# A change to a kernel

A Trainium2 kernel in Tile for eight cores. Each change is traced through the code before it is run; then its result is given, and at the end why.

## The inputs

From the reference program:

~~~python
kernel_name = 'mk_seq_postln_d1_jaxref_r8_41ce86'
_drawn_inputs = setup_float32
def setup_float32(seed: int=0):
    np.random.seed(seed)
    _w = jnp.asarray
    def _L0_attn_setup():
        import jax, jax.numpy as jnp
        import numpy as np
        HEADS = 16
        DIM_HEAD = 64
        B, T, C = (4, 256, 128)
        def apply_rope(x):
            d = x.shape[-1]
            seq_len = x.shape[1]
            inv_freq = 1.0 / 10000.0 ** (jnp.arange(0, d, 2, dtype=jnp.float32) / d)
            pos = jnp.arange(seq_len, dtype=jnp.float32)
            ang = pos[:, None] * inv_freq[None, :]
            sin = jnp.sin(ang)[None]
            cos = jnp.cos(ang)[None]
            x1, x2 = (x[..., 0::2], x[..., 1::2])
            rot = jnp.stack([x1 * cos - x2 * sin, x1 * sin + x2 * cos], axis=-1)
            return rot.reshape(x.shape)
        key = jax.random.key(0)
        ks = jax.random.split(key, 6)
        inner = HEADS * DIM_HEAD
        w = 0.02
        return {'x': jax.random.normal(ks[0], (B, T, C), dtype=jnp.float32), 'Wq': jax.random.normal(ks[1], (C, inner), dtype=jnp.float32) * w, 'Wk': jax.random.normal(ks[2], (C, inner), dtype=jnp.float32) * w, 'Wv': jax.random.normal(ks[3], (C, inner), dtype=jnp.float32) * w, 'Wo': jax.random.normal(ks[4], (inner, C), dtype=jnp.float32) * w, 'bo': jnp.zeros((C,), dtype=jnp.float32)}
    _L0_attn_in = _L0_attn_setup()
    def _L0_ffn_setup():
        import jax, jax.numpy as jnp
        import numpy as np
        B, S, H, E, K, I = (4, 256, 128, 8, 2, 512)
        GATE_EPS = 1e-06
        LN_EPS = 1e-05
        key = jax.random.key(0)
        k0, k1, k2, k3 = jax.random.split(key, 4)
        x = jax.random.normal(k0, (B, S, H), jnp.float32)
        gate_w = jax.random.normal(k1, (E, H), jnp.float32) * np.float32(np.sqrt(2.0 / (H + E)))
        expert_bias = jnp.zeros((E,), jnp.float32)
        w_up = jax.random.normal(k2, (E, I, H), jnp.float32) * np.float32(np.sqrt(2.0 / (H + I)))
        w_down = jax.random.normal(k3, (E, H, I), jnp.float32) * np.float32(np.sqrt(2.0 / (H + I)))
        return {'x': x, 'gate_w': gate_w, 'expert_bias': expert_bias, 'w_up': w_up, 'w_down': w_down}
    _L0_ffn_in = _L0_ffn_setup()
    _d = {'L0_attn_x': _L0_attn_in['x'], 'L0_attn_Wq': _L0_attn_in['Wq'], 'L0_attn_Wk': _L0_attn_in['Wk'], 'L0_attn_Wv': _L0_attn_in['Wv'], 'L0_attn_Wo': _L0_attn_in['Wo'], 'L0_attn_bo': _L0_attn_in['bo'], 'L0_ffn_gate_w': _L0_ffn_in['gate_w'], 'L0_ffn_expert_bias': _L0_ffn_in['expert_bias'], 'L0_ffn_w_up': _L0_ffn_in['w_up'], 'L0_ffn_w_down': _L0_ffn_in['w_down']}
    _x0 = _d['L0_attn_x']
    _d['L0_attn_x'] = jax.random.normal(jax.random.fold_in(jax.random.key(0), 1), (8, 512, 128), dtype=_x0.dtype)
    del _x0
    return _d
def setup_float32(seed=0):
    import zlib
    import numpy as np
    out = dict(_drawn_inputs(seed))
    spreads = {'L0_attn_bo': (0.0, 0.1), 'L0_ffn_expert_bias': (0.0, 0.1)}
    factors = {'L0_attn_Wq': 8.0, 'L0_attn_Wk': 8.0}
    for name, (base, spread) in spreads.items():
        noise = np.random.default_rng([zlib.crc32(name.encode()), seed]).standard_normal(out[name].shape)
        drawn = base * np.exp(spread * noise) if base else spread * noise
        out[name] = jnp.asarray(drawn.astype(out[name].dtype))
    for name, factor in factors.items():
        out[name] = (out[name] * factor).astype(out[name].dtype)
    return out
def setup_inputs():
    return {k: jnp.asarray(v).astype(jnp.bfloat16) for k, v in setup_float32(0).items()}
~~~

## The kernel

This version passes the check below.

~~~python
import ml_dtypes
import numpy as np
from concourse import bass, mybir
BF = mybir.dt.bfloat16
F32 = mybir.dt.float32
ACT = mybir.ActivationFunctionType
OP = mybir.AluOpType
ALL = [list(range(8))]
ET = mybir.EngineType
COMPUTE = (ET.PE, ET.Activation, ET.DVE, ET.Pool)
def input_shard_spec():
    s = ("core_a", "core_b", "hbm")
    return {
        "L0_attn_x": (s, None, None),
        "L0_ffn_w_up": (s, None, None),
        "L0_ffn_w_down": (s, None, None),
    }
def kernel(tc, ins, outs):
    nc = tc.nc
    T, C, H, D, E, I = 512, 128, 16, 64, 8, 512
    out = outs[0]
    NWARM = 9
    f = np.arange(32, dtype=np.float64)
    ang = np.arange(T, dtype=np.float64)[None, :] * (1.0 / 10000.0 ** (2 * f / D))[:, None]
    co = np.tile(np.repeat(np.cos(ang), 2, axis=0), (2, 1))
    si = np.tile(np.repeat(np.sin(ang), 2, axis=0) * np.tile([[-1.0], [1.0]], (32, 1)), (2, 1))
    tab = np.concatenate([co, si], axis=1)
    tab_d = nc.inline_tensor(tab.astype(ml_dtypes.bfloat16), name="rope_tab")
    id_d = nc.inline_tensor(np.eye(128, dtype=np.float32), name="ident")
    idb_d = nc.inline_tensor(np.eye(128).astype(ml_dtypes.bfloat16), name="identb")
    with (
        tc.sbuf_pool(name="const", bufs=1) as cp,
        tc.sbuf_pool(name="work", bufs=4) as wp,
        tc.psum_pool(name="ps_s", bufs=2) as pss,
        tc.psum_pool(name="ps_w", bufs=4) as psw,
        tc.manual_schedule(engines=set(COMPUTE)),
    ):
        x_t = cp.tile([128, 2, 2, C], BF, name="x_t")
        nc.sync.dma_start(out=x_t[:], in_=ins["L0_attn_x"][0].rearrange("(a p n) d -> p a n d", a=2, n=2))
        idb = cp.tile([128, 128], BF, name="idb")
        nc.scalar.dma_start(out=idb[:], in_=idb_d[:, :])
        wq = cp.tile([128, 1024], BF, name="wq")
        wk = cp.tile([128, 1024], BF, name="wk")
        wv = cp.tile([128, 1024], BF, name="wv")
        cs = cp.tile([128, 2, T], BF, name="cs")
        nc.sync.dma_start(out=wq[:, 0:256], in_=ins["L0_attn_Wq"][:, 0:256])
        nc.scalar.dma_start(out=cs[:], in_=tab_d[:, :].rearrange("p (a t) -> p a t", a=2))
        nc.sync.dma_start(out=wk[:, 0:256], in_=ins["L0_attn_Wk"][:, 0:256])
        nc.sync.dma_start(out=wq[:, 256:1024], in_=ins["L0_attn_Wq"][:, 256:1024])
        nc.sync.dma_start(out=wk[:, 256:1024], in_=ins["L0_attn_Wk"][:, 256:1024])
        nc.sync.dma_start(out=wv[:], in_=ins["L0_attn_Wv"][:, :])
        wu_n = cp.tile([128, 4, 128], BF, name="wu_n")
        nc.sync.dma_start(out=wu_n[:], in_=ins["L0_ffn_w_up"][0].rearrange("(p c) h -> p c h", c=4))
        wd_n = cp.tile([128, 512], BF, name="wd_n")
        nc.sync.dma_start(out=wd_n[:], in_=ins["L0_ffn_w_down"][0])
        wo = cp.tile([128, 8, C], BF, name="wo")
        nc.sync.dma_start(out=wo[:], in_=ins["L0_attn_Wo"][:, :].rearrange("(g p) c -> p g c", p=128))
        gw = cp.tile([8, 128], BF, name="gw")
        nc.sync.dma_start(out=gw[:], in_=ins["L0_ffn_gate_w"][:, :])
        bo_b = cp.tile([128, C], BF, name="bo_b")
        nc.sync.dma_start(out=bo_b[:], in_=ins["L0_attn_bo"][:].partition_broadcast(128))
        eb_b = cp.tile([128, E], BF, name="eb_b")
        nc.sync.dma_start(out=eb_b[:], in_=ins["L0_ffn_expert_bias"][:].partition_broadcast(128))
        idf = cp.tile([128, 128], F32, name="idf")
        nc.sync.dma_start(out=idf[:], in_=id_d[:, :])
        nc.scalar.preload_act_table(ACT.Exp)
        vA = cp.tile([128, 4, H, D + 1], BF, name="vA")
        nc.gpsimd.memset(vA[:, :, :, D : D + 1], 1.0)
        mhalf = cp.tile([128, 2], F32, name="mhalf")
        nc.gpsimd.memset(mhalf[:], -0.5)
        wqs = cp.tile([128, 1024], BF, name="wqs")
        wks = cp.tile([128, 1024], BF, name="wks")
        def swap(copy, w, ws, lo, hi):
            copy(
                ws[:, lo:hi].rearrange("c (f two) -> c f two", two=2),
                w[:, lo:hi].rearrange("c (f two) -> c f two", two=2)[:, :, ::-1],
            )
        swap(nc.scalar.copy, wq, wqs, 0, 256)
        swap(nc.vector.tensor_copy, wk, wks, 0, 256)
        for lo in (256, 640):
            swap(nc.gpsimd.tensor_copy, wq, wqs, lo, lo + 384)
            swap(nc.gpsimd.tensor_copy, wk, wks, lo, lo + 384)
        warm = cp.tile([128, 512], BF, name="warm")
        nc.vector.memset(warm[:], 0.0)
        warm_ps = psw.tile([128, 512], F32, name="w")
        for i in range(NWARM):
            nc.tensor.matmul(warm_ps[:], warm[:, 0:128], warm[:])
        xT = cp.tile([128, T], BF, name="xT")
        for a in range(2):
            xT_ps = psw.tile([128, 2, 128], BF, name="w")
            for n in range(2):
                nc.tensor.transpose(xT_ps[:, n, :], x_t[:, a, n, :], idb[:])
            (nc.scalar.copy if a else nc.vector.tensor_copy)(
                xT[:, a * 256 : a * 256 + 256].rearrange("c (p n) -> c p n", n=2), xT_ps[:].rearrange("c n p -> c p n")
            )
        mine = cp.tile([128, 1024], BF, name="mine")
        every = cp.tile([128, 8, 1024], BF, name="every")
        def turn_weights():
            wu_ps = psw.tile([128, 1024], BF, name="w")
            for c in range(4):
                nc.tensor.transpose(wu_ps[:, c * 128 : (c + 1) * 128], wu_n[:, c, :], idb[:])
            wdv = wd_n[:].rearrange("h (p c) -> h c p", c=4)
            for c in range(4):
                nc.tensor.transpose(wu_ps[:, 512 + c * 128 : 512 + (c + 1) * 128], wdv[:, c, :], idb[:])
            nc.vector.tensor_copy(mine[:], wu_ps[:])
            with tc.collective(replica_groups=ALL, shared_outs=[every[:]], sems=1) as cc:
                (recv,) = cc.sems
                inc = cc.remote_dma_broadcast_einops(every[:], mine[:], remote_sem=recv, repeat="R p f -> S p R f")
                cc.wait_inc(recv, inc, acquire=[every[:]])
        gwT = cp.tile([128, 8], F32, name="gwT")
        xb = cp.tile([128, 4, C], F32, name="xb")
        def small_prep():
            gw_ps = psw.tile([128, 8], BF, name="w")
            nc.tensor.transpose(gw_ps[:], gw[:], idb[:8, :8])
            nc.vector.tensor_copy(gwT[:], gw_ps[:])
            nc.gpsimd.tensor_add(
                xb[:], x_t[:].rearrange("p a n d -> p (a n) d"), bo_b[:].unsqueeze(1).to_broadcast([128, 4, C])
            )
        def make_v(c, n):
            v_ps = psw.tile([128, 512], F32, name="w")
            nc.tensor.matmul(v_ps[:], xT[:, c * 128 : (c + 1) * 128], wv[:, n * 512 : (n + 1) * 512])
            yield
            nc.scalar.copy(vA[:, c, n * 8 : n * 8 + 8, 0:D], v_ps[:].rearrange("p (h d) -> p h d", d=D))
        rot = {(nm, g): cp.tile([128, T], BF, name=f"{nm}{g}") for nm in "qk" for g in range(8)}
        def make_rot(nm, g, hf, via_act, pool_add):
            w, ws = (wq, wqs) if nm == "q" else (wk, wks)
            ts = slice(hf * 256, hf * 256 + 256)
            ps = psw.tile([128, 2, 256], F32, name="w")
            wg = w[:, g * 128 : (g + 1) * 128]
            nc.tensor.matmul(ps[:, 0, :], wg, xT[:, ts])
            nc.tensor.matmul(ps[:, 1, :], ws[:, g * 128 : (g + 1) * 128], xT[:, ts])
            src = ps
            if via_act:
                yield
                src = wp.tile([128, 2, 256], BF, name="rs")
                nc.scalar.copy(src[:], ps[:])
            yield
            m = wp.tile([128, 2, 256], BF, name="rm")
            nc.vector.tensor_mul(m[:], src[:], cs[:, :, ts])
            (nc.gpsimd if pool_add else nc.vector).tensor_add(rot[nm, g][:, ts], m[:, 0, :], m[:, 1, :])
        PT = {}
        def off(kb, c):
            if c < 2:
                return c * 128 if kb == 0 else 256
            base = {0: 384, 1: 640, 2: 896, 3: 1152}[kb]
            return base + (0 if kb == 3 else (c - 2) * 128)
        regions = [
            (0, 384, [(0, 0, 256), (1, 128, 256)]),
            (384, 512, [(0, 256, 512), (1, 256, 512)]),
            (896, 384, [(2, 256, 512), (3, 384, 512)]),
        ]
        def scores(g, rg):
            q, k = rot["q", g], rot["k", g]
            base, width, parts = regions[rg]
            s_ps = pss.tile([128, 2, 512], F32, name="s")
            o = 0
            for kb, q0, q1 in parts:
                for j in range(2):
                    r0 = 64 * j
                    nc.tensor.matmul(
                        s_ps[:, j, o : o + q1 - q0],
                        k[r0 : r0 + 64, kb * 128 : (kb + 1) * 128],
                        q[r0 : r0 + 64, q0:q1],
                        tile_position=(r0, 0),
                    )
                o += q1 - q0
            dst = PT[g][:, :, base : base + width]
            nc.scalar.activation(dst, s_ps[:, :, 0:width], ACT.Exp, scale=0.125)
            if rg != 1:
                dg = PT[g][:, :, base : base + 384].rearrange("p h (b q) -> p h b q", q=128)[:, :, 0:3:2, :]
                nc.gpsimd.affine_select(
                    dg, dg, pattern=[[0, 2], [0, 2], [1, 128]], compare_op=OP.is_ge, fill=0.0, base=0, channel_multiplier=-1
                )
        OT = cp.tile([128, 8, T], BF, name="OT")
        rz_all = cp.tile([128, 4, H], F32, name="rz_all")
        def attend(g, c, on):
            o_ps = psw.tile([128, 4, 65], F32, name="w")
            for j in range(4):
                for kb in range(c + 1):
                    o = off(kb, c)
                    nc.tensor.matmul(
                        o_ps[:, j, :], PT[2 * g + j // 2][:, j % 2, o : o + 128], vA[:, kb, g * 4 + j, :], start=(kb == 0), stop=(kb == c)
                    )
            yield
            rz = rz_all[:, c, g * 4 : g * 4 + 4].unsqueeze(2)
            nc.vector.reciprocal(rz, o_ps[:, :, 64:65])
            nc.vector.tensor_mul(on[:, c % 2], o_ps[:, :, 0:64], rz.to_broadcast([128, 4, D]))
        def turn_out(g, hf, on):
            t_ps = psw.tile([128, 2, 2, 128], BF, name="w")
            for n in range(2):
                for i in range(2):
                    nc.tensor.transpose(
                        t_ps[:, i, n, :], on[:, n, 2 * i : 2 * i + 2, :].rearrange("p j d -> p (j d)"), idb[:]
                    )
            yield
            nc.vector.tensor_copy(
                OT[:, g * 2 : g * 2 + 2, hf * 256 : hf * 256 + 256], t_ps[:].rearrange("p i n q -> p i (n q)")
            )
        def run(it):
            for _ in it:
                pass
        def layernorm_stats(y, tag):
            st = wp.tile([128, 2, 6], F32, name=f"st{tag}")
            mv = wp.tile([128, 2, 2], F32, name=f"mv{tag}")
            for n in range(2):
                nc.vector.bn_stats(st[:, n, :], y[:, n, :])
                nc.vector.bn_aggr(mv[:, n, :], st[:, n, :])
            ve = wp.tile([128, 2], F32, name=f"ve{tag}")
            nc.vector.tensor_scalar(ve[:], mv[:, :, 1], 1e-5, None, op0=OP.add)
            rs = wp.tile([128, 2], F32, name=f"rs{tag}")
            nc.gpsimd.tensor_tensor(rs[:], ve[:], mhalf[:], OP.pow)
            return mv, rs
        x1 = cp.tile([128, 4, C], F32, name="x1")
        x1Tb = cp.tile([128, T], BF, name="x1Tb")
        gate = cp.tile([128, 4, E], F32, name="gate")
        def post_attn(hf, turn_copy=nc.vector.tensor_copy):
            hs = slice(hf * 256, hf * 256 + 256)
            y_ps = psw.tile([128, 2, C], F32, name="w")
            otv = OT[:, :, hs].rearrange("p i (q n) -> p i n q", n=2)
            for n in range(2):
                for i in range(8):
                    nc.tensor.matmul(y_ps[:, n, :], otv[:, i, n, :], wo[:, i, :], start=(i == 0), stop=(i == 7))
            yield
            y = wp.tile([128, 2, C], F32, name="y")
            nc.vector.tensor_add(y[:], y_ps[:], xb[:, hf * 2 : hf * 2 + 2, :])
            mv, rs = layernorm_stats(y, "a")
            yield
            for n in range(2):
                nc.vector.tensor_scalar(
                    x1[:, hf * 2 + n, :], y[:, n, :], mv[:, n, 0:1], rs[:, n : n + 1], op0=OP.subtract, op1=OP.mult
                )
            yield
            xt_ps = psw.tile([128, 256], F32, name="w")
            for n in range(2):
                nc.tensor.transpose(xt_ps[:, n * 128 : (n + 1) * 128], x1[:, hf * 2 + n, :], idf[:])
            yield
            x1Tf = wp.tile([128, 256], F32, name="x1Tf")
            turn_copy(x1Tb[:, hs], xt_ps[:])
            nc.vector.tensor_copy(x1Tf[:], xt_ps[:])
            yield
            l_ps = psw.tile([128, 2, E], F32, name="w")
            for n in range(2):
                nc.tensor.matmul(l_ps[:, n, :], x1Tf[:, n * 128 : (n + 1) * 128], gwT[:])
            yield
            L = wp.tile([128, 2, E], F32, name="L")
            nc.vector.tensor_add(L[:], l_ps[:], eb_b[:].unsqueeze(1).to_broadcast([128, 2, E]))
            m8 = wp.tile([128, 2, 8], F32, name="m8")
            for n in range(2):
                nc.vector.max(m8[:, n, :], L[:, n, :])
            dl = wp.tile([128, 2, E], F32, name="dl")
            nc.vector.tensor_sub(dl[:], L[:], m8[:, :, 0:1].to_broadcast([128, 2, E]))
            mk = wp.tile([128, 2, E], F32, name="mk")
            nc.vector.tensor_tensor(mk[:], L[:], m8[:, :, 1:2].to_broadcast([128, 2, E]), OP.is_ge)
            yield
            th = wp.tile([128, 2, E], F32, name="th")
            nc.scalar.activation(th[:], dl[:], ACT.Tanh, scale=0.5)
            yield
            om = wp.tile([128, 2, E], F32, name="om")
            nc.vector.tensor_scalar(om[:], th[:], -1.0, 1.0, op0=OP.mult, op1=OP.add)
            nc.vector.reciprocal(om[:], om[:])
            ex = wp.tile([128, 2, E], F32, name="ex")
            nc.vector.scalar_tensor_tensor(ex[:], th[:], 1.0, om[:], op0=OP.add, op1=OP.mult)
            em = wp.tile([128, 2, E], F32, name="em")
            nc.vector.tensor_mul(em[:], ex[:], mk[:])
            zs = wp.tile([128, 2, 2], F32, name="zs")
            nc.vector.reduce_sum(zs[:, :, 0:1], ex[:], axis=mybir.AxisListType.X)
            nc.vector.reduce_sum(zs[:, :, 1:2], em[:], axis=mybir.AxisListType.X)
            dn = wp.tile([128, 2, 1], F32, name="dn")
            nc.vector.scalar_tensor_tensor(dn[:], zs[:, :, 0:1], 1e-6, zs[:, :, 1:2], op0=OP.mult, op1=OP.add)
            nc.vector.reciprocal(dn[:], dn[:])
            nc.vector.tensor_mul(gate[:, hf * 2 : hf * 2 + 2, :], em[:], dn[:].to_broadcast([128, 2, E]))
        accs = [cp.tile([128, 2, C], F32, name=f"acc{hf}") for hf in range(2)]
        def ffn_up(hf, e, hT=None):
            u_ps = pss.tile([128, 4, 256], F32, name="s")
            for ic in range(4):
                nc.tensor.matmul(
                    u_ps[:, ic, :], every[:, e, ic * 128 : (ic + 1) * 128], x1Tb[:, hf * 256 : hf * 256 + 256]
                )
            if hT is None:
                hT = wp.tile([128, 4, 256], BF, name="hT")
            nc.scalar.activation(hT[:], u_ps[:], ACT.Gelu)
            return hT
        def ffn_down(hf, e, hT):
            a = accs[hf]
            d_ps = psw.tile([128, 2, C], F32, name="w")
            for n in range(2):
                for ic in range(4):
                    nc.tensor.matmul(
                        d_ps[:, n, :],
                        hT[:, ic, n * 128 : (n + 1) * 128],
                        every[:, e, 512 + ic * 128 : 512 + (ic + 1) * 128],
                        start=(ic == 0),
                        stop=(ic == 3),
                    )
            for n in range(2):
                gt = gate[:, hf * 2 + n, e : e + 1]
                if e == 0:
                    nc.vector.tensor_scalar(a[:, n, :], d_ps[:, n, :], gt, None, op0=OP.mult)
                else:
                    nc.vector.scalar_tensor_tensor(a[:, n, :], d_ps[:, n, :], gt, a[:, n, :], op0=OP.mult, op1=OP.add)
        ones = cp.tile([128, 1], BF, name="ones")
        nc.gpsimd.memset(ones[:], 1.0)
        flag = cp.tile([1, 1], mybir.dt.int32, name="flag")
        def check_sums():
            lo = cp.tile([128, 64], BF, name="lo")
            rza = rz_all[:].rearrange("p c h -> p (c h)")
            nc.vector.tensor_scalar(lo[:], rza, 1e-20, None, op0=OP.is_ge)
            ok = cp.tile([128, 64], BF, name="ok")
            nc.vector.scalar_tensor_tensor(ok[:], rza, 1e20, lo[:], op0=OP.is_le, op1=OP.mult)
            n_ps = psw.tile([1, 64], F32, name="w")
            nc.tensor.matmul(n_ps[:], ones[:], ok[:])
            nok = cp.tile([1, 1], F32, name="nok")
            nc.vector.reduce_sum(nok[:], n_ps[:], axis=mybir.AxisListType.X)
            nc.vector.tensor_copy(flag[:], nok[:])
        def exact_attention():
            for g in range(8):
                for c in range(4):
                    n = (c + 1) * 128
                    s_ps = pss.tile([128, 2, 512], F32, name="s")
                    for j in range(2):
                        r0 = 64 * j
                        nc.tensor.matmul(
                            s_ps[:, j, 0:n],
                            rot["q", g][r0 : r0 + 64, c * 128 : (c + 1) * 128],
                            rot["k", g][r0 : r0 + 64, 0:n],
                            tile_position=(r0, 0),
                        )
                    sf = wp.tile([128, 2, 512], F32, name="fs")
                    nc.vector.tensor_copy(sf[:, :, 0:n], s_ps[:, :, 0:n])
                    dg = sf[:, :, n - 128 : n]
                    nc.gpsimd.affine_select(
                        dg, dg, pattern=[[0, 2], [-1, 128]], compare_op=OP.is_ge, fill=-3e38, base=0, channel_multiplier=1
                    )
                    mx = wp.tile([128, 2], F32, name="fm")
                    nc.vector.reduce_max(mx[:], sf[:, :, 0:n], axis=mybir.AxisListType.X)
                    nc.vector.tensor_scalar(mx[:], mx[:], -0.125, None, op0=OP.mult)
                    pb = wp.tile([128, 2, 512], BF, name="fp")
                    for j in range(2):
                        nc.scalar.activation(pb[:, j, 0:n], sf[:, j, 0:n], ACT.Exp, scale=0.125, bias=mx[:, j : j + 1])
                    t_ps = psw.tile([128, 4, 2, 128], BF, name="w")
                    for kb in range(c + 1):
                        for j in range(2):
                            nc.tensor.transpose(t_ps[:, kb, j, :], pb[:, j, kb * 128 : (kb + 1) * 128], idb[:])
                    for kb in range(c + 1):
                        o = off(kb, c)
                        nc.scalar.copy(PT[g][:, :, o : o + 128], t_ps[:, kb, :, :])
            for g in range(4):
                for hf in range(2):
                    on = wp.tile([128, 2, 4, D], BF, name="on")
                    for n in range(2):
                        run(attend(g, hf * 2 + n, on))
                    run(turn_out(g, hf, on))
        def final(hf, a):
            mv, rs = layernorm_stats(a, "b")
            yield
            z = wp.tile([128, 2, C], F32, name="z")
            for n in range(2):
                nc.vector.tensor_scalar(z[:, n, :], a[:, n, :], mv[:, n, 0:1], rs[:, n : n + 1], op0=OP.subtract, op1=OP.mult)
            nc.vector.scalar_tensor_tensor(z[:], x1[:, hf * 2 : hf * 2 + 2, :], 2.0, z[:], op0=OP.mult, op1=OP.add)
            mv, rs = layernorm_stats(z, "c")
            yield
            fin = wp.tile([128, 2, C], BF, name="fin")
            for n in range(2):
                nc.vector.tensor_scalar(
                    fin[:, n, :], z[:, n, :], mv[:, n, 0:1], rs[:, n : n + 1], op0=OP.subtract, op1=OP.mult
                )
            gath = cp.tile([128, 8, 256], BF, name=f"gath{hf}")
            with tc.collective(replica_groups=ALL, shared_outs=[gath[:]], sems=1) as cc:
                (recv,) = cc.sems
                inc = cc.remote_dma_broadcast_einops(
                    gath[:], fin[:].rearrange("p c d -> p (c d)"), remote_sem=recv, repeat="R p f -> S p R f"
                )
                cc.wait_inc(recv, inc, acquire=[gath[:]])
            nc.sync.dma_start(
                out=out[:, hf * 256 : hf * 256 + 256, :].rearrange("b (p n) d -> p b (n d)", n=2), in_=gath[:]
            )
        for g in range(8):
            PT[g] = cp.tile([128, 2, 1280], BF, name=f"PT{g}")
        UNITS = [(g, 0) for g in range(8)] + [(g, 1) for g in range(8)]
        def rope(t, nm):
            if t >= 16:
                return iter(())
            g, hf = UNITS[t]
            if nm == "q":
                return make_rot("q", g, hf, False, hf == 1)
            return make_rot("k", g, hf, hf == 0, True)
        ons = {}
        def pv(t):
            q, n = divmod(t, 2)
            if n == 0:
                ons[q] = wp.tile([128, 2, 4, D], BF, name="on")
            return attend(q % 4, (q // 4) * 2 + n, ons[q])
        def tout(q):
            return turn_out(q % 4, q // 4, ons.pop(q))
        def gstep(it, n=1):
            for _ in range(n):
                next(it, None)
        start = [rope(t, nm) for t in range(2) for nm in "qk"]
        while start:
            start = [it for it in start if next(it, 0) is None]
        vs = {0: (0, 0), 1: (1, 0), 3: (0, 1), 4: (1, 1), 6: (2, 0), 7: (3, 0), 9: (2, 1), 10: (3, 1)}
        pa0, pa1 = post_attn(0), post_attn(1)
        prev_pv = iter(())
        for t in range(16):
            g, hf = UNITS[t]
            rk, rq = rope(t + 2, "k"), rope(t + 2, "q")
            gstep(rk)
            if t + 2 < 8:
                gstep(rk)
            run(prev_pv)
            gstep(rk)
            scores(g, 0 if hf == 0 else 1)
            gstep(rq, 2)
            if hf:
                scores(g, 2)
            if t >= 2:
                prev_pv = pv(t - 2)
                gstep(prev_pv)
            if t >= 4 and t % 2 == 0:
                run(tout((t - 4) // 2))
            if t in vs:
                run(make_v(*vs[t]))
            if t == 2:
                turn_weights()
            if t == 5:
                small_prep()
            if t == 10:
                gstep(pa0)
            if t > 10:
                gstep(pa0, 2)
        h = ffn_up(0, 0)
        run(prev_pv)
        p = pv(14)
        gstep(p)
        t6 = tout(6)
        gstep(t6)
        h2 = ffn_up(0, 1)
        run(p)
        p = pv(15)
        gstep(p)
        run(t6)
        ffn_down(0, 0, h)
        h = ffn_up(0, 2)
        run(p)
        run(tout(7))
        check_sums()
        ffn_down(0, 1, h2)
        gstep(pa1, 2)
        prev = (0, 2)
        fins = iter(())
        for hf, e in [(0, e) for e in range(3, 8)] + [(1, e) for e in range(8)]:
            h2 = ffn_up(hf, e)
            if (hf, e) == (0, 5):
                n_ok = nc.values_load(flag[:], engines=COMPUTE, min_val=0, max_val=8192)
            ffn_down(*prev, h)
            if hf == 0:
                gstep(pa1, 2)
            if prev == (0, 6):
                run(pa1)
                with tc.If(n_ok < 8192, preferred_fallthrough_block=False):
                    exact_attention()
                    for half in range(2):
                        run(post_attn(half, nc.scalar.copy))
                    for e2 in range(7):
                        ffn_down(0, e2, ffn_up(0, e2))
                    ffn_up(0, 7, h2)
            if prev == (0, 7):
                fins = final(0, accs[0])
            gstep(fins)
            prev, h = (hf, e), h2
        ffn_down(*prev, h)
        run(final(1, accs[1]))
~~~

## The check

Each version is built for the chip and then run in the instruction-level simulator with its race detector on. The run must end, and the outputs must be finite and agree with the reference within bounds. A version can fail by a data race, a semaphore race, a deadlock, NaN or inf, wrong values, a read of memory that it has not written, or a refusal by the build. The simulator fills memory that was never written with NaN and refuses most reads of bytes that still belong to an earlier tile. Tile gives a tile its slot at its first write; tiles of one tag take their slots in the order in which the code first writes them, while other ready work may be reordered; a deadlock over slots is found when the kernel is built. The race detector takes semaphore waits and drains, with what follows from them, as order. Queue order serves between TensorE's matmuls and transposes, except in the row-tile case below; on another engine it does not order a compute instruction's write after an earlier compute instruction's read, whatever the distance. It also counts as data races, when nothing orders them, two engines on one PSUM bank and 32-partition quadrant, reads included; two matmuls from different row tiles of one tiling mode into one bank and quadrant; and two Pool instructions in which different Q7 cores both read or both write the same 16 partitions, the cores being counted from each operand's start partition. A wait on an engine's compute instruction covers its earlier compute instructions. Most reads of SBUF or PSUM bytes last written under another tensor's name are refused, padding included.

## Change 1, to the kernel above

~~~diff
--- before.py
+++ after.py
@@ -307,6 +307,7 @@
             nc.vector.tensor_scalar(lo[:], rza, 1e-20, None, op0=OP.is_ge)
             ok = cp.tile([128, 64], BF, name="ok")
             nc.vector.scalar_tensor_tensor(ok[:], rza, 1e20, lo[:], op0=OP.is_le, op1=OP.mult)
+            yield
             n_ps = psw.tile([1, 64], F32, name="w")
             nc.tensor.matmul(n_ps[:], ones[:], ok[:])
             nok = cp.tile([1, 1], F32, name="nok")
@@ -333,7 +334,7 @@
                     )
                     mx = wp.tile([128, 2], F32, name="fm")
                     nc.vector.reduce_max(mx[:], sf[:, :, 0:n], axis=mybir.AxisListType.X)
-                    nc.vector.tensor_scalar(mx[:], mx[:], -0.125, None, op0=OP.mult)
+                    nc.gpsimd.tensor_scalar(mx[:], mx[:], -0.125, None, op0=OP.mult)
                     pb = wp.tile([128, 2, 512], BF, name="fp")
                     for j in range(2):
                         nc.scalar.activation(pb[:, j, 0:n], sf[:, j, 0:n], ACT.Exp, scale=0.125, bias=mx[:, j : j + 1])
@@ -350,7 +351,9 @@
                     for n in range(2):
                         run(attend(g, hf * 2 + n, on))
                     run(turn_out(g, hf, on))
-        def final(hf, a):
+        fins = [cp.tile([128, 2, C], BF, name=f"fin{hf}") for hf in range(2)]
+        def final(hf):
+            a = accs[hf]
             mv, rs = layernorm_stats(a, "b")
             yield
             z = wp.tile([128, 2, C], F32, name="z")
@@ -359,16 +362,17 @@
             nc.vector.scalar_tensor_tensor(z[:], x1[:, hf * 2 : hf * 2 + 2, :], 2.0, z[:], op0=OP.mult, op1=OP.add)
             mv, rs = layernorm_stats(z, "c")
             yield
-            fin = wp.tile([128, 2, C], BF, name="fin")
+            fin = fins[hf]
             for n in range(2):
                 nc.vector.tensor_scalar(
                     fin[:, n, :], z[:, n, :], mv[:, n, 0:1], rs[:, n : n + 1], op0=OP.subtract, op1=OP.mult
                 )
+        def send(hf):
             gath = cp.tile([128, 8, 256], BF, name=f"gath{hf}")
             with tc.collective(replica_groups=ALL, shared_outs=[gath[:]], sems=1) as cc:
                 (recv,) = cc.sems
                 inc = cc.remote_dma_broadcast_einops(
-                    gath[:], fin[:].rearrange("p c d -> p (c d)"), remote_sem=recv, repeat="R p f -> S p R f"
+                    gath[:], fins[hf][:].rearrange("p c d -> p (c d)"), remote_sem=recv, repeat="R p f -> S p R f"
                 )
                 cc.wait_inc(recv, inc, acquire=[gath[:]])
             nc.sync.dma_start(
@@ -442,31 +446,47 @@
         ffn_down(0, 0, h)
         h = ffn_up(0, 2)
         run(p)
-        run(tout(7))
-        check_sums()
+        chk = check_sums()
+        gstep(chk)
         ffn_down(0, 1, h2)
-        gstep(pa1, 2)
-        prev = (0, 2)
-        fins = iter(())
-        for hf, e in [(0, e) for e in range(3, 8)] + [(1, e) for e in range(8)]:
+        t7 = tout(7)
+        gstep(t7)
+        h2 = ffn_up(0, 3)
+        run(t7)
+        ffn_down(0, 2, h)
+        prev, h = (0, 3), h2
+        fin0 = final(0)
+        plan = {
+            (0, 4): ([pa1], [pa1]),
+            (0, 5): ([chk], [pa1]),
+            (0, 6): ([pa1], [pa1]),
+            (0, 7): ([pa1], [pa1, pa1]),
+            (1, 0): ([], [pa1]),
+            (1, 2): ([], [fin0]),
+            (1, 3): ([], [fin0]),
+            (1, 4): ([], [fin0]),
+        }
+        for hf, e in [(0, e) for e in range(4, 8)] + [(1, e) for e in range(8)]:
             h2 = ffn_up(hf, e)
-            if (hf, e) == (0, 5):
-                n_ok = nc.values_load(flag[:], engines=COMPUTE, min_val=0, max_val=8192)
+            before, after = plan.get((hf, e), ((), ()))
+            for it in before:
+                gstep(it)
+            if (hf, e) == (1, 5):
+                n_ok = nc.values_load(flag[:], engines=COMPUTE, min_val=0, max_val=8200)
             ffn_down(*prev, h)
-            if hf == 0:
-                gstep(pa1, 2)
-            if prev == (0, 6):
-                run(pa1)
-                with tc.If(n_ok < 8192, preferred_fallthrough_block=False):
-                    exact_attention()
-                    for half in range(2):
-                        run(post_attn(half, nc.scalar.copy))
-                    for e2 in range(7):
-                        ffn_down(0, e2, ffn_up(0, e2))
-                    ffn_up(0, 7, h2)
-            if prev == (0, 7):
-                fins = final(0, accs[0])
-            gstep(fins)
+            for it in after:
+                gstep(it)
             prev, h = (hf, e), h2
+        run(pa1)
+        run(fin0)
         ffn_down(*prev, h)
-        run(final(1, accs[1]))
+        with tc.If(n_ok < 8193, preferred_fallthrough_block=False):
+            exact_attention()
+            for hf in range(2):
+                run(post_attn(hf, nc.scalar.copy))
+                for e in range(8):
+                    ffn_down(hf, e, ffn_up(hf, e))
+            run(final(0))
+        send(0)
+        run(final(1))
+        send(1)
~~~

### Trace

1. The hunks in order.
- `check_sums` gains a `yield` between `ok` and `n_ps` (tag "w"), so it becomes a generator.
- The scaling of `mx` ([128, 2] F32, tag "fm") in `exact_attention` moves from VectorE to Pool.
- `fin` leaves the work pool for two const tiles `fin0` and `fin1`. `final` takes only `hf`.
- The gather and output DMA move into `send(hf)`, keeping names `gath0` and `gath1` and one semaphore each.
- The driver moves: `chk`, `t7`, a `plan` table for `pa1`, `chk` and `fin0`, `values_load` at (1, 5) with max 8200, and the `If` after the last `ffn_down` with bound 8193. Its body rebuilds both halves and runs `final(0)`. After it come `send(0)`, `final(1)` and `send(1)`.

2. Which way does the branch go? `ok` is [128, 64] of ones and zeros; the matmul with `ones` sums 128 partitions and `reduce_sum` adds 64 columns. The most it can be is 128 × 64 = 8192. `n_ok < 8193` therefore holds on every run, and the fallback always executes. The declared range 0 to 8200 contains 8192 and does not decide the comparison. So the `If` body must itself be correct.

3. Is `check_sums` stepped far enough, on complete data? `run(p)` for `pv(15)` precedes `gstep(chk)`, so all 16 attends (g 0 to 3, c 0 to 3) have written the 64 columns of `rz_all`. The second `gstep(chk)` at (0, 5) writes `n_ps`, `nok` and `flag`. `values_load` comes at (1, 5), eight trips later. The read has its writer.

4. `pa1` has eight yields, hence nine segments. The plan gives (0,4) two, (0,5) one, (0,6) two, (0,7) three and (1,0) one: nine. `t7` finishes before (0,4), so all of `OT` half 1 is there for segment 1. `x1Tb` half 1 is segment 5, at (0,6), before `ffn_up(1, 0)`. `gate` half 1 is segment 9, after `ffn_down(0, 7)` in trip (1,0), and `ffn_down(1, 0)` follows in trip (1,1).

5. `fin0` steps at (1,2), (1,3) and (1,4). `accs[0]` receives its last addition in trip (1,0), where prev is (0,7). All three segments of `final(0)` are then done, and `run(pa1)` and `run(fin0)` issue nothing more.

6. Expert order: up 0, 1, down 0, up 2, down 1, up 3, down 2, then the loop from (0,4) with prev (0,3). Each (hf, e) gets one up and one down; the last, (1,7), is drained before the `If`. At most two or three of four `hT` slots are live. For tag "w", `y_ps`, `xt_ps` and `l_ps` each cross one `ffn_down`, giving two live tiles of four. No slot cycle arises, and no work tile spans the `If`.

7. The fallback, first trip g=0, c=0: n=128. The two row tiles write `s_ps[:, 0, 0:128]` and `s_ps[:, 1, 0:128]`; the j stride is 512 × 4 = 2048 bytes, so they lie in different banks. At c=3, n=512 fills exactly one bank each. The copy reads only `0:n`, and every later read of `sf` is inside `0:n`.

8. The mask: pattern `[[0, 2], [-1, 128]]` with channel multiplier 1 keeps p − k ≥ 0, with queries on partitions. The fill -3e38 times 0.125 stays finite, and Exp gives 0. The diagonal is kept, so every maximum is finite and the bias `-0.125 * max` keeps every exponent at or below rounding of 0. No overflow follows.

9. Is `nc.gpsimd.tensor_scalar` on `mx` legal and ordered? Operand and result are SBUF F32 from partition 0; no PSUM is touched, which the Trainium skill forbids to GpSimd. It reads what VectorE's `reduce_max` wrote and ScalarE reads its result: cross-engine dependencies on a tile, for which Tile emits semaphores. Its Pool neighbour `affine_select` touches `sf`, also from partition 0, so each core stays on its own 16 partitions.

10. Transposes put keys on partitions: `t_ps` is 4 × 2 × 128 × 2 = 2048 bytes, one bank. Only kb ≤ c is written and copied. `off` for c=2 gives 384, 640, 896; for c=3, 512, 768, 1024, 1152; for c=0, 0; for c=1, 128 and 256. These are what `attend` reads, so `PT` is fully rebuilt. `rot`, `vA`, `wo`, `xb` and `every` have their own names in the const pool and remain whole.

11. In the body `post_attn(hf, nc.scalar.copy)` has ScalarE copy `xt_ps` to `x1Tb` while VectorE copies the same bank to `x1Tf`. Can the two reads collide? The Trainium skill's PSUM page counts reads against reads on one bank and quadrant as a collision. Both accesses name one tile, however, and Tile serializes two engines on one bank within a tensor. That suspicion fails.

12. Rebuilding sums: `ffn_down(hf, 0, ...)` uses the plain `tensor_scalar`, which overwrites `accs[hf]`, so nothing is doubled. The body does e 0 to 7 for both halves, after that half's `x1Tb` and `gate`. `final(0)` then rewrites `fins[0]` from new `x1` and `accs[0]`. `final(1)` runs only after the `If`, on rebuilt half 1. Stale data is not sent.

13. Does anything in the body need an engine without `n_ok`? It uses TensorE, ScalarE, VectorE and Pool only, which are `COMPUTE`; the collectives and the sync DMA are in `send`, outside. Each `send` is called once, so each `gath` name is created once. All cores meet the collectives in one order: weights, half 0, half 1. `fins[0]` has its writer before `send(0)` and `fins[1]` before `send(1)`.

14. Space: the "fin" tag held four 512-byte slots and goes; two 512-byte const tiles come. SBUF shrinks. PSUM tags are unchanged at 4 + 4 banks.

15. Weighing: no fault was found. The deciding alteration is the bound 8193, which sends every run through code formerly skipped. That code recomputes the same attention, with the maximum subtracted, so values should agree as closely as before. The riskiest new access is the pair of reads of `xt_ps` by ScalarE and VectorE, now executed; what closes it is that both read the one tile, which Tile orders by bank. Remaining doubt lies in the branch's machinery. A pass is forecast.

Verdict before the run: it passes the check (chance of passing: 80 in 100).

### Result

The version passed the check.

## Why change 1 passed

A near version read memory that it had not written, or went out of bounds:

~~~text
concourse.bass_interp.WorkerFailure: Worker process crashed during simulation: 1 (exit code 1), 2 (exit code 1), 3 (exit code 1), 5 (exit code 1), 6 (exit code 1)
Worker 1 raised RuntimeError: Attempt to read data for sbuf tensor gate_194 (id: 49) accessed memory that's uninitialized
(The other workers' errors are in this exception's `raised`, and on stderr.)
~~~

From that version to this one:

~~~diff
--- before.py
+++ after.py
@@ -461,7 +461,6 @@
             (0, 5): ([chk], [pa1]),
             (0, 6): ([pa1], [pa1]),
-            (0, 7): ([], []),
-            (1, 0): ([pa1], [pa1]),
-            (1, 1): ([], [pa1, pa1]),
+            (0, 7): ([pa1], [pa1, pa1]),
+            (1, 0): ([], [pa1]),
             (1, 2): ([], [fin0]),
             (1, 3): ([], [fin0]),
@@ -474,5 +473,5 @@
                 gstep(it)
             if (hf, e) == (1, 5):
-                n_ok = nc.values_load(flag[:], engines=COMPUTE, min_val=0, max_val=8192)
+                n_ok = nc.values_load(flag[:], engines=COMPUTE, min_val=0, max_val=8200)
             ffn_down(*prev, h)
             for it in after:
@@ -482,5 +481,5 @@
         run(fin0)
         ffn_down(*prev, h)
-        with tc.If(n_ok < 8192, preferred_fallthrough_block=False):
+        with tc.If(n_ok < 8193, preferred_fallthrough_block=False):
             exact_attention()
             for hf in range(2):
~~~

`post_attn` has eight yields, so `pa1` has nine segments, and `gate[:, hf * 2 : hf * 2 + 2, :]` is written only in the ninth. `ffn_down(1, 0)` is the first reader of half 1's columns, in trip (1, 1), because `ffn_down(*prev, h)` lags one trip. The ninth segment must therefore be issued before that call.

The plan gives `pa1` two steps at (0, 4), one at (0, 5), two at (0, 6), three at (0, 7) and one at (1, 0). The ninth is `(1, 0): ([], [pa1])`, one trip ahead of the reader. `x1Tb` half 1 comes in segment 5, at (0, 6), before `ffn_up(1, 0)`.

The near version also spent nine steps, but left (0, 7) empty and placed the last two in `(1, 1): ([], [pa1, pa1])`. The `after` list runs below `ffn_down(*prev, h)`, so `ffn_down(1, 0)` read `gate` unwritten; the message names `gate_194` as uninitialized. A read issued in program order before its writer gets no dependency on it. That rule follows from the code and the message.

The bound 8193 always takes the branch, since 128 × 64 is 8192. The arm rewrites `PT`, `x1`, `gate` and `accs`, then runs `final(0)` before `send(0)`. It would not have covered a read earlier in the loop.

On a chip. No chip run of this version is shown, and a pass in the simulator leaves that open.

The trace in hindsight. The forecast was right. Step 4 decided it: it counted nine segments and set the ninth, in trip (1, 0), before `ffn_down(1, 0)` in trip (1, 1). The nine steps recount as 2 + 1 + 2 + 3 + 1.



The result settles, for the simulator, the doubt in step 15 about "the branch's machinery", and that the rebuilt values agree within bounds, which that step had only expected. It also bears out step 9 on Pool's `tensor_scalar` and step 11 on the ScalarE and VectorE reads of `xt_ps`, since the arm runs every time. The path on which the arm is skipped is not run.

To carry over. When a schedule table redistributes a generator's steps, find the segment that writes each buffer and check that it is issued before the first reader, counting steps after the lagged consumer as too late; an unchanged total proves nothing.
